# A change to a kernel

A Trainium2 kernel in raw Bass. Each change is traced through the code before it is run; then its result is given, and at the end why.

## The inputs

The reference program's inputs, by name, type and shape:

~~~text
L0_attn_x: float32 [8, 512, 128]
L0_attn_w_attn: float32 [128, 384]
L0_attn_b_attn: float32 [384]
L0_attn_w_proj: float32 [128, 128]
L0_attn_b_proj: float32 [128]
L0_ffn_router_w: float32 [128, 8]
L0_ffn_expert_bias: float32 [8]
L0_ffn_w1: float32 [8, 128, 128]
L0_ffn_w2: float32 [8, 128, 128]
L0_ffn_w3: float32 [8, 128, 128]
L0_ffn_sw1: float32 [128, 128]
L0_ffn_sw2: float32 [128, 128]
L0_ffn_sw3: float32 [128, 128]
~~~

## The kernel

This version passes the check below. Parts that the changes do not touch are left out, as marked.

~~~python
import concourse.bass as bass
from concourse import mybir
from contextlib import ExitStack
F32 = mybir.dt.float32
BF16 = mybir.dt.bfloat16
I32 = mybir.dt.int32
ALU = mybir.AluOpType
ACT = mybir.ActivationFunctionType
AX = mybir.AxisListType.X
B, T, C = 8, 512, 128
H = 16
HD = C // H
P = 128
QT = T // P
NT = B * QT
NE = 8
PARTS = 3
KROWS = PARTS * PARTS * HD
KTAU = KROWS + PARTS
ROWSETS = H * QT
CH = 4
TOP = 8
NJ = NE + 1
HALF = T // 2
TILES = 2 * NJ
LAG = 2
SLACK = -0.1
EARLY = 3
TAU_LATENCY = 8
TRANSPOSED_WAIT = 0.5
RELU = 0.6
BEHIND = 2
NORM = 2
SORT = 13
ROUTE = 19
MASKED = -1e30
EPS = 1e-5
SBANKS = 3
NEWTON = 24
FEW = 3
CLOSE = 3e-6
JOBS = 40
SCALE = 1.0 / float(HD) ** 0.5
class Batch:
    def __init__(self, n):
        self.n, self.pair, self.p = n, n // 2, n % 2
BATCHES = [Batch(n) for n in range(B)]
def tiles_of_transposed(g):
    for j in range(4):
        yield 0, [(j, 0)]
    for j in range(4):
        yield 1, [(j, 1), (j, 3)]
    for j in (0, 2):
        yield 2, [(j, 2), (j + 1, 2)]
class Order:
    PE = dict(up=0.85, down=0.43, transposed=0.22, turn_out=0.9, turn_x1=0.9, logits=1.7, project_x=0.9,
              project_qk=0.85, project_v=1.7, project_y=1.7, turn_gates=0.2, count_short=0.1, turn_tau=0.2)
    DVE = dict(sort=22.5, residual=2.2, sum_out=2.2, scale_x1=1.1, scale_out=1.1, flags=1.2, route=0.1, fix=1.3)
    SCORES_PE, SCORES_DVE = 0.054, 0.13
    SCORES_PE0, SCORES_DVE0 = 0.054, 0.27
    TIMES_V = (0.92, 0.92, 0.43)
    EXPERT_POOL = 1.48
    def __init__(self):
        self.items = []
        self.pe = self.dve = self.pool = self.act = 0.0
        self.relu = [0.0, 0.0]
        self.banks = [0.0] * SBANKS
        self.hidden = []
        self.batch, self.row = None, 0
    def add(self, kind, b, *args):
        if b is None:
            return
        self.items.append((kind, b) + args)
        if kind == "scores":
            keys = args[0] % QT + 1
            self.pe = max(self.pe, self.banks[0]) + self.SCORES_PE * keys + self.SCORES_PE0
            self.dve = max(self.dve, self.pe) + self.SCORES_DVE * keys + self.SCORES_DVE0
            self.banks = self.banks[1:] + [self.dve]
            return
        if kind == "up":
            self.pool = max(self.pool, self.pe + 1.4) + self.EXPERT_POOL
            self.hidden.append(self.pool)
        elif kind == "down":
            self.pe = max(self.pe, self.hidden.pop(0))
        elif kind == "transposed":
            self.pe = max(self.pe, self.relu[0])
            self.act = max(self.act, self.pe + TRANSPOSED_WAIT) + RELU
            self.relu = [self.relu[1], self.act]
        elif kind == "times_v":
            self.pe += self.TIMES_V[args[1]]
        self.pe += self.PE.get(kind, 0.0)
        self.dve += self.DVE.get(kind, 0.0)
    def scores_of(self, b):
        self.batch, self.row = b, 0
    def scores(self, n=1):
        for _ in range(n):
            if self.batch and self.row < ROWSETS:
                self.add("scores", self.batch, self.row)
                self.row += 1
                if self.row == ROWSETS:
                    self.add("sort", self.batch)
    def fill(self):
        ready = max(self.pe, self.relu[0]) + SLACK
        while self.batch and self.row < ROWSETS and self.banks[0] <= ready:
            self.scores()
            ready = max(self.pe, self.relu[0]) + SLACK
def schedule():
    def known(n):
        return BATCHES[n] if 0 <= n < B else None
    order = Order()
    add = order.add
    def project(b):
        yield add("project_x", b)
        yield add("project_qk", b, 0)
        yield add("project_qk", b, 1)
        yield add("project_v", b)
        add("second_parts", b)
        yield add("store_parts", b)
    def choose(b):
        yield add("turn_x1", b)
        yield None
        yield add("logits", b)
        yield None
        yield add("route", b, 0)
        add("route", b, 1)
        yield add("softmax", b)
        yield None
        for step in range(2, ROUTE):
            yield add("route", b, step)
        yield add("turn_gates", b)
    def experts(b):
        for j in range(TILES + LAG):
            if j < TILES:
                add("up", b, j)
            if j >= LAG:
                add("down", b, j - LAG)
            yield
# ... lines 138 to 155 left out
    for s in range(-1, B + 2):
# ... lines 157 to 159 left out
            expert = experts(o)
        if o and s < B:
            while order.pe < order.dve - EARLY and next(expert, True) is None:
                pass
        add("count_short", b)
        order.pe = max(order.pe, order.dve)
        add("residual", f)
        add("flags", b)
        next(expert, None)
        add("fix", b)
        order.pe = max(order.pe, order.dve)
        add("turn_tau", b)
        add("scale_x1", f)
        tau_sent = order.pe + TAU_LATENCY
        for _ in expert:
            order.fill()
        add("pad_v", b)
        add("load_residual", b)
        add("bias_residual", b)
        while b and c and order.pe < tau_sent and order.row < ROWSETS:
            order.scores()
        order.fill()
        add("copy_out", o)
        chosen, projected = choose(f), project(p)
        if s == B - 1:
            add("turn_out", o)
            add("sum_out", o)
            expert = experts(f)
            for n, _ in enumerate(attention(b)):
                if n == 30:
                    add("scale_out", o)
                next(chosen, None)
                if next(chosen, True):
                    next(expert, None)
        else:
            for n, _ in enumerate(attention(b)):
                order.fill()
# ... lines 197 to 215 left out
def program(nc, x, w_attn, b_attn, w_proj, b_proj, router_w, expert_bias, w1, w2, w3, sw1, sw2, sw3, out):
    q_parts = nc.dram_tensor("q_parts", (B, PARTS, C, T), BF16).ap()
    k_parts = nc.dram_tensor("k_parts", (B, PARTS, C, T), BF16).ap()
    gates_dram = nc.dram_tensor("gates_t", (NT * NE, P), F32).ap()
    ctx = ExitStack()
    with ctx:
        def sb(name, shape, dt=F32):
            return ctx.enter_context(nc.sbuf_tensor(name, shape, dt))
        def ps(name):
            return ctx.enter_context(nc.psum_tensor(name, [P, T], F32))
        def sem(name):
            return ctx.enter_context(nc.semaphore(name))
# ... lines 228 to 235 left out
        minus_half = sb("minus_half", [P, QT])
# ... lines 237 to 256 left out
        top = sb("top", [P, ROWSETS, CH, TOP])
# ... lines 258 to 273 left out
        fix_over2 = sb("fix_over2", [P, T], BF16)
        fix_open = sb("fix_open", [P, 1], BF16)
        open_i = sb("open_i", [1, 1], I32)
        tau_t = sb("tau_t", [ROWSETS, P])
        tau_rest = sb("tau_rest", [ROWSETS, P])
        tau_parts = sb("tau_parts", [ROWSETS, PARTS, P], BF16)
        y_sb = sb("y_sb", [P, T])
        x_res = sb("x_res", [P, QT, C])
        summed = sb("summed", [P, QT, C])
        stats = sb("stats", [P, QT, 6])
        moments = sb("moments", [P, QT, 2])
        shifted = sb("shifted", [P, QT])
        rstd = sb("rstd", [P, QT])
        x1 = [sb(f"x1_{i}", [P, QT, C]) for i in range(3)]
        x1_t = sb("x1_t", [P, T])
        score = sb("score", [P, QT, NE])
        biased = sb("biased", [P, QT, NE])
        equal = sb("equal", [P, QT, NE])
        chosen = [sb(f"chosen{k}", [P, QT, NE]) for k in range(2)]
        most = sb("most", [P, QT])
        gates = sb("gates", [P, QT, NE])
        g_t = sb("g_t", [QT * NE, P])
        gate = [sb(f"gate{i}", [P, QT // 2, NE, P]) for i in range(2)]
        silu = [sb(f"silu{i}", [P, HALF]) for i in range(2)]
        lin = [sb(f"lin{i}", [P, HALF]) for i in range(2)]
        hid = [sb(f"hid{i}", [P, HALF]) for i in range(LAG + 1)]
        o_t = sb("o_t", [P, T])
        f_summed = sb("f_summed", [P, QT, C])
        f_stats = sb("f_stats", [P, QT, 6])
        f_moments = sb("f_moments", [P, QT, 2])
        f_shifted = sb("f_shifted", [P, QT])
        f_rstd = sb("f_rstd", [P, QT])
        s_ps = [ps(f"s_ps{i}") for i in range(SBANKS)]
        t_ps = [ps(f"t_ps{i}") for i in range(2)]
        y_ps = ps("y_ps")
        misc = ps("misc")
        work = ps("work")
        consts = sem("consts")
        rows_of_ones = sem("rows_of_ones")
        v_zeroed = sem("v_zeroed")
        bias_scaled = sem("bias_scaled")
        first_loaded = sem("first_loaded")
        loaded = sem("loaded")
        x_loaded = sem("x_loaded")
# ... lines 318 to 347 left out
        residual_read = sem("residual_read")
        norm_step = sem("norm_step")
        var_shifted = sem("var_shifted")
        rstd_ready = sem("rstd_ready")
        x1_ready = sem("x1_ready")
        x1_turned = sem("x1_turned")
        x1_copied = sem("x1_copied")
        logits_ready = sem("logits_ready")
        route_step = sem("route_step")
        exped = sem("exped")
        gates_turned = sem("gates_turned")
        gates_copied = sem("gates_copied")
        gates_stored = sem("gates_stored")
        gate_loaded = [sem(f"gate_loaded{i}") for i in range(2)]
        up_ready = sem("up_ready")
        up_act = sem("up_act")
        gate_step = sem("gate_step")
        hid_ready = sem("hid_ready")
        down_done = sem("down_done")
        o_copied = sem("o_copied")
        o_turned = sem("o_turned")
        o_read = sem("o_read")
        f_norm_step = sem("f_norm_step")
        f_var_shifted = sem("f_var_shifted")
        f_rstd_ready = sem("f_rstd_ready")
        result_ready = sem("result_ready")
        sent = sem("sent")
        block = ctx.enter_context(nc.Block())
        items = schedule()
        CONSTS = 13
        LATER_LOADS = 11
        def each(eng, parts_of):
            for kind, b, *args in items:
                if kind in parts_of:
                    parts_of[kind](b, *args)
        def banks_of_experts(b):
            if b.n >= B - 2:
                return s_ps[0], s_ps[1], s_ps[2]
            return work, t_ps[0], t_ps[1]
        def flagged_tiles(eng, body):
            listed = eng.value_load(plan_i[0:1, 0:1], min_val=0, max_val=TOP)
            with eng.If(listed):
                with eng.Fori(0, listed) as i:
                    body(eng.value_load(list_i[0:1, bass.ds(i, 1)], min_val=0, max_val=ROWSETS - 1))
                more = eng.value_load(plan_i[0:1, 1:2], min_val=0, max_val=1)
                with eng.If(more):
                    with eng.Fori(0, ROWSETS) as r:
                        flag = eng.value_load(short_i[0:1, bass.ds(r, 1)], min_val=0, max_val=1)
                        with eng.If(flag):
                            body(r)
        def take_turn(eng, sem):
            eng.wait_ge(sem, 1)
            eng.sem_clear(sem)
        @block.sync
        def _(sp):
            def load_x(b):
                sp.dma_start(x_in[:], x[b.n].rearrange("(t p) c -> p t c", p=P)).then_inc(x_loaded, 16)
# ... lines 405 to 413 left out
            for dst, shared, routed in ((wu, sw1, w1), (wv, sw3, w3), (wd, sw2, w2)):
                sp.dma_start(dst[:, 0, :], shared).then_inc(loaded, 16)
                sp.dma_start(dst[:, 1:NJ, :], routed.rearrange("e p n -> p e n")).then_inc(loaded, 16)
            def project_x(b):
                if b.n + 1 < B:
                    sp.wait_ge(pre_ready, 4 * b.n + 1)
                    load_x(BATCHES[b.n + 1])
            def store_parts(b):
                for i in range(PARTS):
                    if i == 0:
                        sp.wait_ge(pre_act, 8 * b.n + 5)
                    elif i == 1:
                        sp.wait_ge(pre_act, 8 * b.n + 8)
                    else:
                        sp.wait_ge(pre_pool, 4 * b.n + 4)
                    for j, dst in enumerate((q_parts, k_parts)):
                        to = bass.AP(dst.tensor, (b.n * PARTS + i) * (C * T), [[T, H], [H * T, HD], [1, T]])
                        sp.dma_start(to, parts[j][:, i, :]).then_inc(stored, 16)
            def load_stacks(b):
# ... lines 433 to 439 left out
                for u in range(PARTS):
                    src = bass.AP(q_parts.tensor, base + u * C * T, [[0, PARTS], [H * T, HD], [1, H * T]])
                    sp.dma_start(q_st[p][24 * u:24 * u + 24, :], src).then_inc(stacks[p], 16)
                src = bass.AP(k_parts.tensor, base, [[0, PARTS], [H * T, PARTS * HD], [1, H * T]])
                sp.dma_start(k_st[p][0:KROWS, :], src).then_inc(stacks[p], 16)
            def turn_tau(b):
                sp.wait_ge(tau_pool, 2 * b.n + 2)
                for i in range(PARTS):
                    sp.dma_start(q_st[b.p][KROWS + i:KROWS + i + 1, :].rearrange("a (r t) -> a r t", t=P),
                                 tau_parts[:, i, :]).then_inc(tau_rows, 16)
            def load_residual(b):
                sp.wait_ge(residual_read, b.n)
                sp.dma_start(x_res[:], x[b.n].rearrange("(t p) c -> p t c", p=P)).then_inc(res_loaded, 16)
            def turn_gates(b):
                sp.wait_ge(gates_copied, b.n + 1)
                rows = QT * NE
                sp.dma_start(gates_dram[b.n * rows:(b.n + 1) * rows, :], g_t[:]).then_inc(gates_stored, 16)
                sp.wait_ge(gates_stored, 16 * b.n + 16)
                sp.wait_ge(hid_ready, TILES * b.n)
                for i in range(2):
                    size = rows // 2 * P
                    src = bass.AP(gates_dram.tensor, (2 * b.n + i) * size, [[0, P], [1, size]])
                    sp.dma_start(gate[i][:].rearrange("p t e n -> p (t e n)"), src).then_inc(gate_loaded[i], 16)
            def scale_out(b):
                sp.wait_ge(result_ready, b.n + 1)
                sp.dma_start(out[b.n].rearrange("(t p) c -> p t c", p=P), f_summed[:]).then_inc(sent, 16)
            each(sp, dict(project_x=project_x, store_parts=store_parts, load_stacks=load_stacks,
                          turn_tau=turn_tau, load_residual=load_residual, turn_gates=turn_gates,
# ... lines 468 to 470 left out
        def _(pool):
            nc.gpsimd.memset(ident[:], 0.0).then_inc(consts, 1)
            pool.wait_ge(consts, 1)
            nc.gpsimd.affine_select(out=ident[:], in_=ident[:], compare_op=ALU.not_equal, fill=1.0,
                                    base=0, pattern=[[-1, P]], channel_multiplier=1).then_inc(consts, 1)
            nc.gpsimd.memset(mask_q[:], 0.0).then_inc(consts, 1)
            nc.gpsimd.memset(restart[:], 1.0).then_inc(consts, 1)
            pool.wait_ge(consts, 4)
            nc.gpsimd.affine_select(out=mask_q[:], in_=mask_q[:], compare_op=ALU.is_ge, fill=MASKED,
                                    base=T - P, pattern=[[-1, 2 * T - P]],
                                    channel_multiplier=1).then_inc(consts, 1)
            nc.gpsimd.memset(restart[:, :, 0:1], 0.0).then_inc(consts, 1)
            nc.gpsimd.tensor_copy(ident16[:], ident[:]).then_inc(consts, 1)
            nc.gpsimd.memset(minus_half[:], -0.5).then_inc(consts, 1)
            nc.gpsimd.memset(ones_col[:], 1.0).then_inc(consts, 1)
            nc.gpsimd.memset(zeros[:], 0.0).then_inc(consts, 1)
            nc.gpsimd.iota(countdown[:], pattern=[[-1, ROWSETS]], base=ROWSETS, channel_multiplier=0,
                           allow_small_or_imprecise_dtypes=True).then_inc(consts, 1)
# ... lines 489 to 494 left out
            def project_qk(b, j):
                pool.wait_ge(pre_act, 8 * b.n + 3 + 2 * j)
                nc.gpsimd.tensor_tensor(rest[j][:], rest[j][:], parts[j][:, 0, :], ALU.subtract
                                        ).then_inc(pre_pool, 1)
            def second_parts(b):
                for j in range(2):
                    pool.wait_ge(pre_act, 8 * b.n + 7 + j)
                    nc.gpsimd.tensor_tensor(parts[j][:, 2, :], rest[j][:], parts[j][:, 1, :], ALU.subtract
                                            ).then_inc(pre_pool, 1)
            def turn_tau(b):
                pool.wait_ge(tau_act, 3 * b.n + 2)
                nc.gpsimd.tensor_tensor(tau_rest[:], tau_t[:], tau_parts[:, 0, :], ALU.subtract).then_inc(tau_pool, 1)
                pool.wait_ge(tau_act, 3 * b.n + 3)
                nc.gpsimd.tensor_tensor(tau_parts[:, 2, :], tau_rest[:], tau_parts[:, 1, :],
                                        ALU.subtract).then_inc(tau_pool, 1)
            def pad_v(b):
                if b.n == 0:
                    pool.wait_ge(v_zeroed, 1)
                    pool.wait_ge(loaded, LATER_LOADS * 16)
                pool.wait_ge(av_done, 12 * b.n)
                pool.wait_ge(pre_act, 8 * b.n + 6)
                for r in range(4):
                    dst = v_pad[:].rearrange("p k (j r) c -> p k j r c", r=4)[:, :, :, r, HD * r:HD * r + HD]
                    src = v_nat[b.n % 3][:].rearrange("p k (j r d) -> p k j r d", r=4, d=HD)[:, :, :, r, :]
                    bias = bias_v[:].rearrange("p (j r d) -> p j r d", r=4, d=HD)[:, :, r, :]
                    bias = bias.unsqueeze(1).broadcast_to([P, QT, 4, HD])
                    last = nc.gpsimd.tensor_tensor(dst, src, bias, ALU.add)
                last.then_inc(v_padded, 1)
            def bias_residual(b):
                pool.wait_ge(res_loaded, 16 * b.n + 16)
                nc.gpsimd.tensor_tensor(x_res[:], x_res[:], bias_y[:].unsqueeze(1).broadcast_to([P, QT, C]),
                                        ALU.add).then_inc(res_biased, 1)
            def mask(b, g, blk):
                pool.wait_ge(p_ready, JOBS * b.n + 10 * g + (4, 8, 10)[blk])
                for kt in ((0,), (1, 3), (2,))[blk]:
                    at = T - P if kt == 3 else 0
                    on_diagonal = p_t[blk][:, :, at:at + P]
                    last = nc.gpsimd.affine_select(out=on_diagonal, in_=on_diagonal, compare_op=ALU.is_ge,
                                                   fill=0.0, base=0, pattern=[[0, 4], [1, P]],
                                                   channel_multiplier=-1)
                last.then_inc(p_masked, 1)
            def one_over_deviation(b, step, moments, shifted, var_shifted, rstd, ready):
                pool.wait_ge(step, NORM * b.n + NORM)
                nc.gpsimd.tensor_scalar(shifted[:], moments[:, :, 1], EPS, None, ALU.add).then_inc(var_shifted, 1)
                pool.wait_ge(var_shifted, b.n + 1)
                nc.gpsimd.tensor_tensor(rstd[:], shifted[:], minus_half[:], ALU.pow).then_inc(ready, 1)
            def residual(b):
                one_over_deviation(b, norm_step, moments, shifted, var_shifted, rstd, rstd_ready)
            def sum_out(b):
                one_over_deviation(b, f_norm_step, f_moments, f_shifted, f_var_shifted, f_rstd, f_rstd_ready)
            def up(b, j):
                half, k, h = j // NJ, j % NJ, hid[j % (LAG + 1)]
                pool.wait_ge(up_act, 2 * TILES * b.n + 2 * j + 2)
                if b.n or j > LAG:
                    pool.wait_ge(down_done, TILES * b.n + j - LAG)
                product = nc.gpsimd.tensor_tensor(h[:], silu[j % 2][:], lin[j % 2][:], ALU.mult)
                if k:
                    product.then_inc(gate_step, 1)
                    pool.wait_ge(gate_step, 2 * NE * b.n + half * NE + k)
                    if k == 1:
                        pool.wait_ge(gate_loaded[half], 16 * b.n + 16)
                    h3 = h[:].rearrange("p (t n) -> p t n", n=P)
                    product = nc.gpsimd.tensor_tensor(h3, h3, gate[half][:, :, k - 1, :], ALU.mult)
                product.then_inc(hid_ready, 1)
            each(pool, dict(project_qk=project_qk, second_parts=second_parts, turn_tau=turn_tau,
                            pad_v=pad_v, bias_residual=bias_residual, mask=mask, residual=residual, sum_out=sum_out, up=up))
        @block.tensor
        def _(pe):
            pe.wait_ge(consts, 2)
            pe.wait_ge(first_loaded, 32)
            pe.sem_inc(s_free, SBANKS)
            pe.sem_inc(fix_done, 1)
            def project_x(b):
                pe.wait_ge(x_loaded, 16 * b.n + 16)
                if b.n:
                    pe.wait_ge(pre_act, 8 * b.n - 2)
                if b.n > 3:
                    pe.wait_ge(o_read, b.n - 3)
                for t in range(QT):
                    last = nc.tensor.transpose(work[:, t * P:(t + 1) * P], x_in[:, t, :], ident[:])
                last.then_inc(pre_ready, 1)
            def project_qk(b, j):
                pe.wait_ge(pre_act, 8 * b.n + 1 + 2 * j)
                nc.tensor.matmul(work[:], w_sb[:, j * C:(j + 1) * C], x_t[:], start=True, stop=True
                                 ).then_inc(pre_ready, 1)
            def project_v(b):
                pe.wait_ge(pre_act, 8 * b.n + 5)
                for t in range(QT):
                    last = nc.tensor.matmul(work[:, t * P:(t + 1) * P], x_t[:, t * P:(t + 1) * P],
                                            w_sb[:, 2 * C:3 * C], start=True, stop=True)
                last.then_inc(pre_ready, 1)
            def scores(b, r):
                p, h, qt = b.p, r // QT, r % QT
                if r == 0:
                    pe.wait_ge(stacks[p], 64 * b.pair + 64)
                    pe.wait_ge(consts, CONSTS)
                    pe.wait_ge(loaded, LATER_LOADS * 16)
                pe.wait_ge(s_free, ROWSETS * b.n + r + 1)
                bank = s_ps[(b.n * ROWSETS + r) % SBANKS]
                w = (qt + 1) * P
                nc.tensor.matmul(bank[:, 0:w], q_st[p][0:KROWS, h * T + qt * P:h * T + qt * P + P],
                                 k_st[p][0:KROWS, h * T:h * T + w], start=True, stop=False)
                nc.tensor.matmul(bank[:, w - P:w], ident16[:], mask_q[:, T - P:T], start=False, stop=True
                                 ).then_inc(s_ready, 1)
            def count_short(b):
                pe.wait_ge(tau_ready, b.n + 1)
                pe.wait_ge(residual_read, b.n)
                nc.tensor.matmul(misc[0:1, 0:ROWSETS], ones_col[:], short[:], start=True, stop=True
                                 ).then_inc(short_counted, 1)
            def fix(b):
                pe.wait_ge(flags_ready, b.n + 1)
                def scores_to_fix(r):
                    p = b.p
                    take_turn(pe, fix_done)
                    pe.wait_ge(y_copied, b.n)
                    nc.tensor.matmul(misc[:], q_st[p][0:KROWS, bass.ds(r * P, P)],
                                     k_st[p][0:KROWS, bass.ds(r // QT * T, T)], start=True, stop=False)
                    nc.tensor.matmul(misc[:], ident16[:], mask_q[:, bass.ds((QT - 1 - r % QT) * P, T)],
                                     start=False, stop=True).then_inc(fix_scores, 1)
                    take_turn(pe, fix_tried)
                    nc.tensor.matmul(y_ps[0:1, 0:1], fix_open[:], ones_col[:], start=True, stop=True
                                     ).then_inc(fix_counted, 1)
                flagged_tiles(pe, scores_to_fix)
            def turn_tau(b):
                pe.wait_ge(tau_final, b.n + 1)
                nc.tensor.transpose(misc[0:ROWSETS, 0:P], neg_tau[:], ident[:]).then_inc(tau_turned, 1)
# ... lines 621 to 636 left out
            def times_v(b, g, blk):
                pe.wait_ge(p_masked, 12 * b.n + 3 * g + blk + 1)
                if g == 0 and blk == 0:
                    pe.wait_ge(v_padded, b.n + 1)
                    pe.wait_ge(y_copied, b.n)
                for kt in ((0,), (1, 3), (2,))[blk]:
                    w, at = T - kt * P, 3 * P if kt == 3 else 0
                    for j in range(4):
                        last = nc.tensor.matmul(y_ps[32 * j:32 * j + 32, kt * P:T], v_pad[:, kt, 4 * j + g, :],
                                                p_t[blk][:, j, at:at + w],
                                                start=(g == 0 and blk == 0), stop=(g == 3 and blk == 2))
                last.then_inc(av_done, 1)
            def project_y(b):
                pe.wait_ge(y_copied, b.n + 1)
                pe.wait_ge(gates_copied, b.n)
                for t in range(QT):
                    last = nc.tensor.matmul(misc[:, t * P:(t + 1) * P], y_sb[:, t * P:(t + 1) * P], wp_sb[:],
                                            start=True, stop=True)
                last.then_inc(y_projected, 1)
            def turn_x1(b):
                pe.wait_ge(x1_ready, b.n + 1)
                if b.n + 1 < B:
                    pe.wait_ge(tau_act, 3 * (b.n + 1) + 2)
                for t in range(QT):
                    last = nc.tensor.transpose(misc[:, t * P:(t + 1) * P], x1[b.n % 3][:, t, :], ident[:])
                last.then_inc(x1_turned, 1)
            def logits(b):
                pe.wait_ge(x1_copied, b.n + 1)
                for t in range(QT):
                    last = nc.tensor.matmul(misc[:, t * NE:(t + 1) * NE], x1_t[:, t * P:(t + 1) * P], rw[:],
                                            start=True, stop=True)
                last.then_inc(logits_ready, 1)
            def turn_gates(b):
                pe.wait_ge(route_step, ROUTE * b.n + ROUTE)
                nc.tensor.transpose(misc[0:QT * NE, 0:P], gates[:].rearrange("p t e -> p (t e)"), ident[:]
                                    ).then_inc(gates_turned, 1)
            def up(b, j):
                half, k = j // NJ, j % NJ
                if j == 0 and b.n >= B - 2:
                    pe.wait_ge(s_free, ROWSETS * B + SBANKS)
                elif j == 0:
                    pe.wait_ge(o_read, b.n)
                    if b.n + 3 < B:
                        pe.wait_ge(pre_act, 8 * (b.n + 3) + 6)
                if j > 1:
                    pe.wait_ge(up_act, 2 * TILES * b.n + 2 * j - 2)
                bank = banks_of_experts(b)[j % 2]
                xs = x1_t[:, half * HALF:(half + 1) * HALF]
                nc.tensor.matmul(bank[:, 0:HALF], wu[:, k, :], xs, start=True, stop=True)
                nc.tensor.matmul(bank[:, HALF:T], wv[:, k, :], xs, start=True, stop=True).then_inc(up_ready, 1)
            def down(b, j):
                half, k = j // NJ, j % NJ
                pe.wait_ge(hid_ready, TILES * b.n + j + 1)
                if j == 0:
                    pe.wait_ge(o_copied, b.n)
                *_, o_ps = banks_of_experts(b)
                nc.tensor.matmul(o_ps[:, half * HALF:(half + 1) * HALF], wd[:, k, :], hid[j % (LAG + 1)][:],
                                 start=k == 0, stop=k == NJ - 1).then_inc(down_done, 1)
            def turn_out(b):
                pe.wait_ge(o_copied, b.n + 1)
                pe.wait_ge(o_read, b.n)
                for t in range(QT):
                    last = nc.tensor.transpose(work[:, t * P:(t + 1) * P], o_t[:, t * P:(t + 1) * P], ident[:])
                last.then_inc(o_turned, 1)
# ... lines 701 to 705 left out
        def _(act):
            act.wait_ge(first_loaded, 32)
            nc.scalar.mul(bias_qk[:, 0:1], bias_qk[:, 0:1], SCALE).then_inc(bias_scaled, 1)
            act.wait_ge(bias_scaled, 1)
            def project_x(b):
                act.wait_ge(pre_ready, 4 * b.n + 1)
                nc.scalar.copy(x_t[:], work[:]).then_inc(pre_act, 1)
            def project_qk(b, j):
                act.wait_ge(pre_ready, 4 * b.n + 2 + j)
                if j == 0:
                    act.wait_ge(stored, 96 * b.n)
                scale = SCALE if j == 0 else 1.0
                for dst in (rest[j][:], parts[j][:, 0, :]):
                    nc.scalar.activation(dst, work[:], ACT.Identity, bias=bias_qk[:, j:j + 1], scale=scale
                                         ).then_inc(pre_act, 1)
            def project_v(b):
                act.wait_ge(pre_ready, 4 * b.n + 4)
                if b.n > 2:
                    act.wait_ge(v_padded, b.n - 2)
                nc.scalar.copy(v_nat[b.n % 3][:].rearrange("p t c -> p (t c)"), work[:]).then_inc(pre_act, 1)
            def second_parts(b):
                for j in range(2):
                    act.wait_ge(pre_pool, 4 * b.n + j + 1)
                    nc.scalar.copy(parts[j][:, 1, :], rest[j][:]).then_inc(pre_act, 1)
            def turn_tau(b):
                act.wait_ge(tau_turned, b.n + 1)
                act.wait_ge(tau_pool, 2 * b.n)
                nc.scalar.copy(tau_t[:], misc[0:ROWSETS, 0:P]).then_inc(tau_act, 1)
                act.wait_ge(tau_rows, 48 * b.n)
                nc.scalar.copy(tau_parts[:, 0, :], misc[0:ROWSETS, 0:P]).then_inc(tau_act, 1)
                act.wait_ge(tau_pool, 2 * b.n + 1)
                nc.scalar.copy(tau_parts[:, 1, :], tau_rest[:]).then_inc(tau_act, 1)
            def transposed(b, n, g, blk, tiles):
                if b.n or g:
                    act.wait_ge(av_done, 12 * b.n + 3 * g + blk - 2)
                act.wait_ge(t_ready, JOBS * b.n + n + 1)
                j = tiles[0][0]
                if blk == 2:
                    dst, src = p_t[2][:, j:j + 2, :], t_ps[n % 2][:].rearrange("p (a n) -> p a n", a=2)
                else:
                    dst, src = p_t[blk][:, j, :], t_ps[n % 2][:]
                nc.scalar.activation(dst, src, ACT.Relu).then_inc(p_ready, 1)
            def copy_y(b):
                act.wait_ge(av_done, 12 * b.n + 12)
                act.wait_ge(y_projected, b.n)
                nc.scalar.copy(y_sb[:], y_ps[:]).then_inc(y_copied, 1)
            def turn_x1(b):
                act.wait_ge(x1_turned, b.n + 1)
                act.wait_ge(up_ready, TILES * b.n)
                nc.scalar.copy(x1_t[:], misc[:]).then_inc(x1_copied, 1)
            def softmax(b):
                act.wait_ge(route_step, ROUTE * b.n + 2)
                nc.scalar.activation(score[:], score[:], ACT.Exp).then_inc(exped, 1)
            def turn_gates(b):
                act.wait_ge(gates_turned, b.n + 1)
                act.wait_ge(gates_stored, 16 * b.n)
                nc.scalar.copy(g_t[:], misc[0:QT * NE, 0:P]).then_inc(gates_copied, 1)
            def up(b, j):
                act.wait_ge(up_ready, TILES * b.n + j + 1)
                if b.n or j > 1:
                    act.wait_ge(hid_ready, TILES * b.n + j - 1)
                bank = banks_of_experts(b)[j % 2]
                nc.scalar.activation(silu[j % 2][:], bank[:, 0:HALF], ACT.Silu).then_inc(up_act, 1)
                nc.scalar.copy(lin[j % 2][:], bank[:, HALF:T]).then_inc(up_act, 1)
            def copy_out(b):
                *_, o_ps = banks_of_experts(b)
                act.wait_ge(down_done, TILES * b.n + TILES)
                act.wait_ge(o_turned, b.n)
                nc.scalar.copy(o_t[:], o_ps[:]).then_inc(o_copied, 1)
            each(act, dict(project_x=project_x, project_qk=project_qk, project_v=project_v,
                           second_parts=second_parts, turn_tau=turn_tau, transposed=transposed,
                           copy_y=copy_y, turn_x1=turn_x1, softmax=softmax, turn_gates=turn_gates, up=up,
                           copy_out=copy_out))
        @block.vector
        def _(dve):
            for i in range(2):
                nc.vector.memset(k_st[i][64:96, :], 1.0).then_inc(rows_of_ones, 1)
            nc.vector.memset(v_pad[:], 0.0).then_inc(v_zeroed, 1)
            dve.wait_ge(consts, CONSTS)
            dve.wait_ge(loaded, LATER_LOADS * 16)
            def chain(sem, b, per):
                n = [0]
                def link(ins):
                    n[0] += 1
                    assert n[0] <= per
                    ins.then_inc(sem, 1)
                    dve.wait_ge(sem, per * b.n + n[0])
                return link
            def scores(b, r):
                dve.wait_ge(s_ready, ROWSETS * b.n + r + 1)
                w = (r % QT + 1) * P
                chunks = s_ps[(b.n * ROWSETS + r) % SBANKS][:, 0:w].rearrange("p (n c) -> p c n", c=CH)
                for k in range(CH):
                    last = nc.vector.max(top[:, r, k, :], chunks[:, k, :])
                last.then_inc(s_free, 1)
            def by_rows(ap):
                return ap.rearrange("p (r i) -> p r i", i=2 * TOP)
            def every_row(table):
                return table[:].unsqueeze(1).broadcast_to([P, ROWSETS, 2 * TOP])
            def thresholds(b):
                link = chain(sort_step, b, SORT)
                dve.wait_ge(s_free, ROWSETS * b.n + SBANKS + ROWSETS)
                def exchange(dst, src, size, stride, count):
                    s = src[:, 0:count].rearrange("p (g a s) -> p g a s", a=2, s=stride)
                    d = dst[:, 0:count].rearrange("p (g a s) -> p g a s", a=2, s=stride)
                    nc.vector.tensor_tensor(d[:, :, 0, :], s[:, :, 0, :], s[:, :, 1, :], ALU.max)
                    link(nc.vector.tensor_tensor(d[:, :, 1, :], s[:, :, 0, :], s[:, :, 1, :], ALU.min))
                pairs = top[:].rearrange("p r (m a) i -> p (r m) a i", a=2)
                merged = m_a[:].rearrange("p (g a i) -> p g a i", a=2, i=TOP)
                nc.vector.tensor_tensor(merged[:, :, 0, :], pairs[:, :, 0, :], pairs[:, :, 1, ::-1], ALU.max)
                link(nc.vector.tensor_tensor(merged[:, :, 1, :], pairs[:, :, 0, :], pairs[:, :, 1, ::-1], ALU.min))
                exchange(m_b, m_a, TOP, 4, ROWSETS * CH * TOP)
                exchange(m_a, m_b, TOP, 2, ROWSETS * CH * TOP)
                exchange(m_b, m_a, TOP, 1, ROWSETS * CH * TOP)
# ... lines 820 to 838 left out
                nc.vector.tensor_tensor(short[:], last_kept[:], tau[:], ALU.is_gt).then_inc(tau_ready, 1)
            def flags(b):
                link = chain(flag_step, b, 3)
                dve.wait_ge(short_counted, b.n + 1)
# ... lines 843 to 853 left out
            def newton_step():
                nc.vector.scalar_tensor_tensor(out=fix_over[:], in0=misc[:], scalar=fix_tau[:, 0:1], in1=zeros[:],
                                               op0=ALU.subtract, op1=ALU.max, accum_out=fix_sum[:, 0:1])
                nc.vector.tensor_scalar(fix_over2[:], misc[:], fix_tau[:, 0:1], 0.0,
                                        ALU.is_gt, ALU.add, accum_out=fix_sum[:, 1:2])
                dve.drain()
                nc.vector.reciprocal(fix_sum[:, 1:2], fix_sum[:, 1:2])
                nc.vector.tensor_scalar(fix_sum[:, 0:1], fix_sum[:, 0:1], 1.0, None, ALU.subtract)
                dve.drain()
                nc.vector.scalar_tensor_tensor(out=fix_tau[:], in0=fix_sum[:, 0:1], scalar=fix_sum[:, 1:2],
                                               in1=fix_tau[:], op0=ALU.mult, op1=ALU.add)
                dve.drain()
            def fix(r):
                nc.vector.tensor_copy(fix_tau[:], tau[:, bass.ds(r, 1)])
                take_turn(dve, fix_scores)
# ... lines 869 to 882 left out
            def fix_thresholds(b):
                flagged_tiles(dve, fix)
                nc.vector.tensor_scalar(neg_tau[:], tau[:], -1.0, None, ALU.mult).then_inc(tau_final, 1)
            def normalise_moments(link, total, stats, moments):
                for t in range(QT):
                    last = nc.vector.bn_stats(stats[:, t, :], total[:, t, :])
                link(last)
                for t in range(QT):
                    last = nc.vector.bn_aggr(moments[:, t, :], stats[:, t, :])
                link(last)
            def residual(b):
                dve.wait_ge(y_projected, b.n + 1)
                dve.wait_ge(res_biased, b.n + 1)
                nc.vector.tensor_tensor(summed[:], misc[:].rearrange("p (t c) -> p t c", c=C), x_res[:],
                                        ALU.add).then_inc(residual_read, 1)
                dve.wait_ge(residual_read, b.n + 1)
                normalise_moments(chain(norm_step, b, NORM), summed, stats, moments)
            def scale_x1(b):
                dve.wait_ge(rstd_ready, b.n + 1)
                for t in range(QT):
                    last = nc.vector.tensor_scalar(x1[b.n % 3][:, t, :], summed[:, t, :],
                                                   moments[:, t, 0:1], rstd[:, t:t + 1], ALU.subtract, ALU.mult)
                last.then_inc(x1_ready, 1)
                dve.wait_ge(x1_ready, b.n + 1)
            logits_ps = misc[:, 0:QT * NE].rearrange("p (t e) -> p t e", e=NE)
            def over_experts(ap):
                return ap.unsqueeze(2).broadcast_to([P, QT, NE])
            def over_tiles(ap):
                return ap.unsqueeze(1).broadcast_to([P, QT, NE])
            def route(b, step):
                dve.wait_ge(route_step, ROUTE * b.n + step)
                if step == 0:
                    dve.wait_ge(logits_ready, b.n + 1)
                    ins = nc.vector.tensor_reduce(most[:], logits_ps, AX, ALU.max)
                elif step == 1:
                    ins = nc.vector.tensor_tensor(score[:], logits_ps, over_experts(most[:]), ALU.subtract)
                elif step == 2:
                    dve.wait_ge(exped, b.n + 1)
                    ins = nc.vector.tensor_reduce(most[:], score[:], AX, ALU.add)
                elif step == 3:
                    ins = nc.vector.reciprocal(most[:], most[:])
                elif step == 4:
                    ins = nc.vector.tensor_tensor(score[:], score[:], over_experts(most[:]), ALU.mult)
                elif step == 5:
# ... lines 927 to 933 left out
                elif step in (9, 15):
                    ins = nc.vector.tensor_reduce(most[:], equal[:], AX, ALU.max)
                elif step in (10, 16):
                    ins = nc.vector.tensor_tensor(chosen[step // 16][:], equal[:], over_experts(most[:]),
                                                  ALU.is_equal)
                elif step == 11:
                    ins = nc.vector.scalar_tensor_tensor(out=biased[:], in0=chosen[0][:], scalar=MASKED,
                                                         in1=biased[:], op0=ALU.mult, op1=ALU.add)
                elif step == 17:
                    ins = nc.vector.tensor_tensor(gates[:], chosen[0][:], chosen[1][:], ALU.add)
                else:
                    ins = nc.vector.tensor_tensor(gates[:], gates[:], score[:], ALU.mult)
                ins.then_inc(route_step, 1)
            def sum_out(b):
                dve.wait_ge(o_turned, b.n + 1)
                dve.wait_ge(sent, 16 * b.n)
                nc.vector.tensor_tensor(f_summed[:], work[:].rearrange("p (t c) -> p t c", c=C), x1[b.n % 3][:],
                                        ALU.add).then_inc(o_read, 1)
                dve.wait_ge(o_read, b.n + 1)
                normalise_moments(chain(f_norm_step, b, NORM), f_summed, f_stats, f_moments)
            def scale_out(b):
                dve.wait_ge(f_rstd_ready, b.n + 1)
                for t in range(QT):
                    last = nc.vector.tensor_scalar(f_summed[:, t, :], f_summed[:, t, :], f_moments[:, t, 0:1],
                                                   f_rstd[:, t:t + 1], ALU.subtract, ALU.mult)
                last.then_inc(result_ready, 1)
                dve.wait_ge(result_ready, b.n + 1)
            each(dve, dict(scores=scores, sort=thresholds, flags=flags, fix=fix_thresholds, residual=residual,
                           scale_x1=scale_x1, route=route, sum_out=sum_out,
                           scale_out=scale_out))
_INS = ["L0_attn_x", "L0_attn_w_attn", "L0_attn_b_attn", "L0_attn_w_proj", "L0_attn_b_proj",
        "L0_ffn_router_w", "L0_ffn_expert_bias", "L0_ffn_w1", "L0_ffn_w2", "L0_ffn_w3",
        "L0_ffn_sw1", "L0_ffn_sw2", "L0_ffn_sw3"]
def kernel(**inputs):
    import numpy as _np
    import concourse.bacc as _bacc
    from concourse import mybir as _mybir
    from concourse.bass_utils import run_bass_kernel_spmd as _run
    nc = _bacc.Bacc("TRN2", target_bir_lowering=False, num_devices=1)
    arrays, args = {}, []
    for name in _INS:
        a = _np.ascontiguousarray(inputs[name])
        arrays[f"in_{name}"] = a
        args.append(nc.dram_tensor(f"in_{name}", a.shape, _mybir.dt.from_np(a.dtype), kind="ExternalInput").ap())
    args.append(nc.dram_tensor("out_0", (B, T, C), _mybir.dt.float32, kind="ExternalOutput").ap())
# ... lines 979 to 982 left out
~~~

## The check

Each version is built for the chip and then run in the instruction-level simulator with its race detector on. The run must end, and the outputs must be finite and agree with the reference within bounds. A version can fail by a data race, a semaphore race, a deadlock, NaN or inf, wrong values, a read of memory that it has not written, or a refusal by the build. The simulator fills memory that was never written with NaN and refuses most reads of bytes that still belong to an earlier tile.

## Change 1, to the kernel above

~~~diff
--- before.py
+++ after.py
@@ -55,7 +55,7 @@
 class Order:
     PE = dict(up=0.85, down=0.43, transposed=0.22, turn_out=0.9, turn_x1=0.9, logits=1.7, project_x=0.9,
               project_qk=0.85, project_v=1.7, project_y=1.7, turn_gates=0.2, count_short=0.1, turn_tau=0.2)
-    DVE = dict(sort=22.5, residual=2.2, sum_out=2.2, scale_x1=1.1, scale_out=1.1, flags=1.2, route=0.1, fix=1.3)
+    DVE = dict(sort=22.5, residual=2.2, sum_out=2.2, flags=1.2, route=0.1, fix=1.3)
     SCORES_PE, SCORES_DVE = 0.054, 0.13
     SCORES_PE0, SCORES_DVE0 = 0.054, 0.27
     TIMES_V = (0.92, 0.92, 0.43)
@@ -169,10 +169,10 @@
         add("fix", b)
         order.pe = max(order.pe, order.dve)
         add("turn_tau", b)
-        add("scale_x1", f)
         tau_sent = order.pe + TAU_LATENCY
         for _ in expert:
             order.fill()
+        add("scale_x1", f)
         add("pad_v", b)
         add("load_residual", b)
         add("bias_residual", b)
@@ -283,6 +283,7 @@
         stats = sb("stats", [P, QT, 6])
         moments = sb("moments", [P, QT, 2])
         shifted = sb("shifted", [P, QT])
+        minus_mean = sb("minus_mean", [P, QT])
         rstd = sb("rstd", [P, QT])
         x1 = [sb(f"x1_{i}", [P, QT, C]) for i in range(3)]
         x1_t = sb("x1_t", [P, T])
@@ -302,6 +303,7 @@
         f_stats = sb("f_stats", [P, QT, 6])
         f_moments = sb("f_moments", [P, QT, 2])
         f_shifted = sb("f_shifted", [P, QT])
+        f_minus_mean = sb("f_minus_mean", [P, QT])
         f_rstd = sb("f_rstd", [P, QT])
         s_ps = [ps(f"s_ps{i}") for i in range(SBANKS)]
         t_ps = [ps(f"t_ps{i}") for i in range(2)]
@@ -362,6 +364,7 @@
         up_ready = sem("up_ready")
         up_act = sem("up_act")
         gate_step = sem("gate_step")
+        product_ready = sem("product_ready")
         hid_ready = sem("hid_ready")
         down_done = sem("down_done")
         o_copied = sem("o_copied")
@@ -533,29 +536,38 @@
                                                    fill=0.0, base=0, pattern=[[0, 4], [1, P]],
                                                    channel_multiplier=-1)
                 last.then_inc(p_masked, 1)
-            def one_over_deviation(b, step, moments, shifted, var_shifted, rstd, ready):
+            def one_over_deviation(b, step, moments, shifted, minus_mean, var_shifted, rstd, ready):
                 pool.wait_ge(step, NORM * b.n + NORM)
                 nc.gpsimd.tensor_scalar(shifted[:], moments[:, :, 1], EPS, None, ALU.add).then_inc(var_shifted, 1)
-                pool.wait_ge(var_shifted, b.n + 1)
-                nc.gpsimd.tensor_tensor(rstd[:], shifted[:], minus_half[:], ALU.pow).then_inc(ready, 1)
+                nc.gpsimd.tensor_scalar(minus_mean[:], moments[:, :, 0], -1.0, None, ALU.mult).then_inc(var_shifted, 1)
+                pool.wait_ge(var_shifted, 3 * b.n + 2)
+                nc.gpsimd.tensor_tensor(rstd[:], shifted[:], minus_half[:], ALU.pow).then_inc(var_shifted, 1)
+                pool.wait_ge(var_shifted, 3 * b.n + 3)
+                nc.gpsimd.tensor_tensor(minus_mean[:], minus_mean[:], rstd[:], ALU.mult).then_inc(ready, 1)
             def residual(b):
-                one_over_deviation(b, norm_step, moments, shifted, var_shifted, rstd, rstd_ready)
+                one_over_deviation(b, norm_step, moments, shifted, minus_mean, var_shifted, rstd, rstd_ready)
             def sum_out(b):
-                one_over_deviation(b, f_norm_step, f_moments, f_shifted, f_var_shifted, f_rstd, f_rstd_ready)
+                one_over_deviation(b, f_norm_step, f_moments, f_shifted, f_minus_mean, f_var_shifted, f_rstd,
+                                   f_rstd_ready)
             def up(b, j):
                 half, k, h = j // NJ, j % NJ, hid[j % (LAG + 1)]
-                pool.wait_ge(up_act, 2 * TILES * b.n + 2 * j + 2)
-                if b.n or j > LAG:
-                    pool.wait_ge(down_done, TILES * b.n + j - LAG)
-                product = nc.gpsimd.tensor_tensor(h[:], silu[j % 2][:], lin[j % 2][:], ALU.mult)
+                if b.n < B - 2:
+                    pool.wait_ge(up_act, 2 * TILES * b.n + 2 * j + 2)
+                    if b.n or j > LAG:
+                        pool.wait_ge(down_done, TILES * b.n + j - LAG)
+                    product = nc.gpsimd.tensor_tensor(h[:], silu[j % 2][:], lin[j % 2][:], ALU.mult)
+                    product.then_inc(gate_step if k else hid_ready, 1)
+                    if k:
+                        pool.wait_ge(gate_step, 2 * NE * b.n + half * NE + k)
+                else:
+                    pool.wait_ge(product_ready, TILES * (b.n - (B - 2)) + j + 1)
+                    if k == 0:
+                        pool.sem_inc(hid_ready, 1)
                 if k:
-                    product.then_inc(gate_step, 1)
-                    pool.wait_ge(gate_step, 2 * NE * b.n + half * NE + k)
                     if k == 1:
                         pool.wait_ge(gate_loaded[half], 16 * b.n + 16)
                     h3 = h[:].rearrange("p (t n) -> p t n", n=P)
-                    product = nc.gpsimd.tensor_tensor(h3, h3, gate[half][:, :, k - 1, :], ALU.mult)
-                product.then_inc(hid_ready, 1)
+                    nc.gpsimd.tensor_tensor(h3, h3, gate[half][:, :, k - 1, :], ALU.mult).then_inc(hid_ready, 1)
             each(pool, dict(project_qk=project_qk, second_parts=second_parts, turn_tau=turn_tau,
                             pad_v=pad_v, bias_residual=bias_residual, mask=mask, residual=residual, sum_out=sum_out, up=up))
         @block.tensor
@@ -767,6 +779,19 @@
                 bank = banks_of_experts(b)[j % 2]
                 nc.scalar.activation(silu[j % 2][:], bank[:, 0:HALF], ACT.Silu).then_inc(up_act, 1)
                 nc.scalar.copy(lin[j % 2][:], bank[:, HALF:T]).then_inc(up_act, 1)
+            def normalise(dst, src, minus_mean, rstd, ready):
+                for t in range(QT):
+                    last = nc.scalar.activation(dst[:, t, :], src[:, t, :], ACT.Identity,
+                                                bias=minus_mean[:, t:t + 1], scale=rstd[:, t:t + 1])
+                last.then_inc(ready, 1)
+            def scale_x1(b):
+                act.wait_ge(rstd_ready, b.n + 1)
+                if b.n > 2:
+                    act.wait_ge(o_read, b.n - 2)
+                normalise(x1[b.n % 3], summed, minus_mean, rstd, x1_ready)
+            def scale_out(b):
+                act.wait_ge(f_rstd_ready, b.n + 1)
+                normalise(f_summed, f_summed, f_minus_mean, f_rstd, result_ready)
             def copy_out(b):
                 *_, o_ps = banks_of_experts(b)
                 act.wait_ge(down_done, TILES * b.n + TILES)
@@ -774,13 +799,14 @@
                 nc.scalar.copy(o_t[:], o_ps[:]).then_inc(o_copied, 1)
             each(act, dict(project_x=project_x, project_qk=project_qk, project_v=project_v,
                            second_parts=second_parts, turn_tau=turn_tau, transposed=transposed,
-                           copy_y=copy_y, turn_x1=turn_x1, softmax=softmax, turn_gates=turn_gates, up=up,
+                           scale_x1=scale_x1, scale_out=scale_out, copy_y=copy_y, turn_x1=turn_x1, softmax=softmax, turn_gates=turn_gates, up=up,
                            copy_out=copy_out))
         @block.vector
         def _(dve):
             for i in range(2):
                 nc.vector.memset(k_st[i][64:96, :], 1.0).then_inc(rows_of_ones, 1)
             nc.vector.memset(v_pad[:], 0.0).then_inc(v_zeroed, 1)
+            nc.vector.memset(top[:, 0:ROWSETS:QT, CH - 1, :], MASKED)
             dve.wait_ge(consts, CONSTS)
             dve.wait_ge(loaded, LATER_LOADS * 16)
             def chain(sem, b, per):
@@ -794,9 +820,9 @@
             def scores(b, r):
                 dve.wait_ge(s_ready, ROWSETS * b.n + r + 1)
                 w = (r % QT + 1) * P
-                chunks = s_ps[(b.n * ROWSETS + r) % SBANKS][:, 0:w].rearrange("p (n c) -> p c n", c=CH)
-                for k in range(CH):
-                    last = nc.vector.max(top[:, r, k, :], chunks[:, k, :])
+                count = CH if r % QT else CH - 1
+                for k in range(count):
+                    last = nc.vector.max(top[:, r, k, :], s_ps[(b.n * ROWSETS + r) % SBANKS][:, k:w:count])
                 last.then_inc(s_free, 1)
             def by_rows(ap):
                 return ap.rearrange("p (r i) -> p r i", i=2 * TOP)
@@ -893,17 +919,11 @@
             def residual(b):
                 dve.wait_ge(y_projected, b.n + 1)
                 dve.wait_ge(res_biased, b.n + 1)
+                dve.wait_ge(x1_ready, b.n)
                 nc.vector.tensor_tensor(summed[:], misc[:].rearrange("p (t c) -> p t c", c=C), x_res[:],
                                         ALU.add).then_inc(residual_read, 1)
                 dve.wait_ge(residual_read, b.n + 1)
                 normalise_moments(chain(norm_step, b, NORM), summed, stats, moments)
-            def scale_x1(b):
-                dve.wait_ge(rstd_ready, b.n + 1)
-                for t in range(QT):
-                    last = nc.vector.tensor_scalar(x1[b.n % 3][:, t, :], summed[:, t, :],
-                                                   moments[:, t, 0:1], rstd[:, t:t + 1], ALU.subtract, ALU.mult)
-                last.then_inc(x1_ready, 1)
-                dve.wait_ge(x1_ready, b.n + 1)
             logits_ps = misc[:, 0:QT * NE].rearrange("p (t e) -> p t e", e=NE)
             def over_experts(ap):
                 return ap.unsqueeze(2).broadcast_to([P, QT, NE])
@@ -951,16 +971,14 @@
                                         ALU.add).then_inc(o_read, 1)
                 dve.wait_ge(o_read, b.n + 1)
                 normalise_moments(chain(f_norm_step, b, NORM), f_summed, f_stats, f_moments)
-            def scale_out(b):
-                dve.wait_ge(f_rstd_ready, b.n + 1)
-                for t in range(QT):
-                    last = nc.vector.tensor_scalar(f_summed[:, t, :], f_summed[:, t, :], f_moments[:, t, 0:1],
-                                                   f_rstd[:, t:t + 1], ALU.subtract, ALU.mult)
-                last.then_inc(result_ready, 1)
-                dve.wait_ge(result_ready, b.n + 1)
+            def up(b, j):
+                if b.n >= B - 2:
+                    dve.wait_ge(up_act, 2 * TILES * b.n + 2 * j + 2)
+                    dve.wait_ge(down_done, TILES * b.n + j - LAG)
+                    product = nc.vector.tensor_tensor(hid[j % (LAG + 1)][:], silu[j % 2][:], lin[j % 2][:], ALU.mult)
+                    product.then_inc(product_ready, 1)
             each(dve, dict(scores=scores, sort=thresholds, flags=flags, fix=fix_thresholds, residual=residual,
-                           scale_x1=scale_x1, route=route, sum_out=sum_out,
-                           scale_out=scale_out))
+                           route=route, sum_out=sum_out, up=up))
 _INS = ["L0_attn_x", "L0_attn_w_attn", "L0_attn_b_attn", "L0_attn_w_proj", "L0_attn_b_proj",
         "L0_ffn_router_w", "L0_ffn_expert_bias", "L0_ffn_w1", "L0_ffn_w2", "L0_ffn_w3",
         "L0_ffn_sw1", "L0_ffn_sw2", "L0_ffn_sw3"]
~~~

### Trace

1. Inventory, in diff order.
 - `Order.DVE` loses two costs, which moves only the modelled schedule.
 - `add("scale_x1", f)` moves behind the expert loop.
 - New SBUF tensors `minus_mean`, `f_minus_mean`, each `[P, 4]`; new semaphore `product_ready`.
 - `one_over_deviation`: four Pool instructions, `var_shifted` now 3 per batch.
 - Pool `up`: the old route for batches 0..5; for 6 and 7 it waits on `product_ready`, and k = 0 becomes `pool.sem_inc(hid_ready, 1)`.
 - ACT gains `scale_x1` and `scale_out`; DVE loses both.
 - DVE memsets `top[:, 0:64:4, 3, :]`; `scores` uses three chunks for r % 4 == 0.
 - DVE `residual` waits on `x1_ready`; DVE gains `up`, writing `hid` for batches 6 and 7.

2. Normalisation on Pool. Batch 0: the first two operations raise `var_shifted` to 2, the wait is `3 * b.n + 2` = 2, the pow makes 3, the wait is 3, and the product increments `ready`. Batch 7: waits 23 and 24. Both adds must have completed to meet 2, so `shifted` and the first `minus_mean` are written before their reads. `ready` follows a wait on the pow, so `rstd` is complete too. The result is x·rstd − mean·rstd, the same function as before. Counts close.

3. Is `minus_mean` or `summed` overwritten while ACT reads? DVE `residual(b)` now has `dve.wait_ge(x1_ready, b.n)`, so ACT's `scale_x1(b-1)` is finished before `summed` changes. Pool's rewrite follows `norm_step`, hence that same wait. For the output side, DVE `sum_out(b)` waits `sent, 16 * b.n`; `sent` follows SP's wait on `result_ready`, hence ACT's reads. Both close.

4. Is `x1[b.n % 3]` free when ACT writes it? At b = 3 the wait is `o_read` ≥ 1, so `sum_out(0)` has read slot 0. At b = 7 it is 5, meaning batch 4, the same slot 1. PE's transposes of the old slot finished before ACT's earlier `turn_x1`, which waited on `x1_turned`. The new `x1` reaches DVE through `o_copied`, `turn_out` and `o_turned`, with ACT's `copy_out(b)` behind its `scale_x1(b)` in strict FIFO. Closed.

5. ACT operands: `bias=minus_mean[:, t:t + 1]` and `scale=rstd[:, t:t + 1]` are per-partition `[128,1]` pointers, a form the Trainium skill's ScalarE page gives. Source and destination are SBUF fp32. In `scale_out` they are the same access pattern, element for element. Legal.

6. Scores. For r % 4 == 0, w = 128 and the slices `k:128:3` hold 43, 43 and 42 elements; each exceeds 8. For r % 4 == 1, `k:256:4` holds 64 elements, exactly the old chunk k. Slot 3 of the first kind is never rewritten by a printed line and holds -1e30 from the memset. The memset has no increment, but the sort waits on `s_free` increments from later DVE instructions in the same FIFO queue. Sorted constants merge as the already masked values do. The formation of `last_kept` is left out and is not judged.

7. DVE `up`, batch 6. j = 0: `up_act` ≥ 218, `down_done` ≥ 106. Tile 15 of batch 5 was the last user of `hid[0]`, and its down gives 16 of 18, so 90 + 16 = 106. j = 3: `down_done` ≥ 109, so down 0 is done and slot 0 is free. j = 17: 123, so down 14 is done, slot 2. The counts agree.

8. Can DVE block there for ever? The list adds `up` j, then `down` j-2. DVE's `up` j needs down j-3, added one trip earlier, and ACT's pair for j, which needs PE's `up` j and tile j-2. Every dependency is earlier in the list or within the same item. The left-out schedule lines are not judged; nothing printed makes a cycle.

9. `product_ready`: at b = 6, j = 0 Pool waits 1; at j = 17, 18; at b = 7, j = 0, 19. DVE adds one per tile. Each gate product thus follows DVE's write of `hid`. `gate_step` stops at batch 5, where its counts are unchanged. Closed.

10. Does the bare `sem_inc` keep `hid_ready` in order? Take b = 6 at the half boundary. Tile 8 has k = 8: Pool waits `product_ready` ≥ 9 and issues the in-place gate multiply on `hid[2]` with `.then_inc(hid_ready, 1)`. Tile 9 has k = 0: Pool waits `product_ready` ≥ 10, then runs `pool.sem_inc(hid_ready, 1)`. Nothing between them waits for the multiply. The Trainium skill's PSUM page says, under engine versus sequencer instructions, that semaphore operations run on the sequencer, which waits only for earlier instructions to be dispatched; such an increment is no completion signal.

11. Could something else order tile 8's multiply before that increment? DVE's product 9 waits `up_act` ≥ 236 and `down_done` ≥ 115, which is down 6. ACT's `up` 9 waits `hid_ready` ≥ 116, tiles 0 to 7 of the batch. PE's `up` 9 waits `up_act` ≥ 232, tile 7. None needs tile 8's multiply. So `product_ready` can be 10 with the multiply in flight.

12. Consequence: `hid_ready` is 116 after tile 7. PE's `down(b, 8)` waits `108 + 8 + 1` = 117. Either the multiply's completion or tile 9's sequencer increment can bring 117. In the second case PE may read `hid[2]` while Pool writes it. ACT's `up` 10 waits on 117 too and is equally ambiguous, though its buffers were released by DVE's product 8. In the old code both increments were attached to Pool engine instructions.

13. Other k = 0 tiles. For b = 6, j = 0 the earlier increments are batch 5's; PE's `down(5, 17)` waits on 108 before `up(6, 0)`, so they are ordered. The same holds for b = 7, j = 0 behind `down(6, 17)`. Batch 7, j = 9 repeats the fault with `hid_ready` 135. The two new SBUF tensors hold 32 bytes per partition.

14. Weighing. The moved normalisation, three-chunk maxima and DVE slot counts close. The one fault is the unattached increment of `hid_ready`, first at batch 6, tile 9: a wait for 117 that two unordered increments can meet. A data race on `hid[2]` follows from it, but the semaphore is its origin and is met first. The doubt is whether the simulator treats a sequencer increment on Pool as ordered behind the engine work; the code itself gives no such order. Forecast: a semaphore race.

Verdict before the run: it fails with a semaphore race (chance of passing: 32 in 100).

### Result

The version failed with a semaphore race.

~~~text
SemaphoreRace: Pool (I-1364) increments semaphore 157:hid_ready from 117 to 118 and is not ordered after PE (I-6444)'s wait for it >= 117, which can be met by Pool (I-1362) (incremented it to 117) and also by this update: on hardware the wait may pass after either.
~~~

## Trying a fix

Steps 10 to 12 found it. The message's 117 is PE's wait in `down(6, 8)`; Pool's I-1362 is tile 8's gate multiply, raising `hid_ready` to 117, and I-1364 is tile 9's bare `pool.sem_inc`, raising it to 118. That increment must wait for the multiply.

~~~diff
--- before.py
+++ after.py
@@ -563,4 +563,5 @@
                     pool.wait_ge(product_ready, TILES * (b.n - (B - 2)) + j + 1)
                     if k == 0:
+                        pool.wait_ge(hid_ready, TILES * b.n + j)
                         pool.sem_inc(hid_ready, 1)
                 if k:
~~~

Before tile 9 of batch 6 Pool now waits for 108 + 9 = 117, so its increment follows every increment that PE's wait counts. Batch 7, tile 9 waits for 135, and the tiles 0 for 108 and 126, in the same way. Pool waits only for its own earlier work, so no cycle arises. The remaining risk is a fault that this one hid, in the final outputs or in left-out lines; passing is likely. Chance of passing: 85 in 100.

The patched version passed the check.

The run confirms that the race on `hid_ready` is gone and that no further fault shows in the check; the patched version was not run on a chip. The patch cures the fault: the bare increment now follows the multiply's completion. It gives up only Pool's running ahead of the preceding gate multiply at tile 9 of batches 6 and 7. The one line mends both of these; by step 13 the tiles 0 were already ordered and did not need it. DVE's products stay.

## Why change 1 failed

A wait is safe against an increment that it did not count if that increment is ordered after the wait or after the increments that it counted. The message applies this rule; tile 9's bare increment met neither condition. Before the change, completion of Pool's engine instructions raised every count of `hid_ready`. By the Trainium skill's PSUM page a chip would be exposed too: PE could read `hid[2]` while Pool still multiplies it (not run).

The trace in hindsight. The forecast of a semaphore race was right and by the true cause. Steps 10 to 12 decided it, and their counts hold. One wording is false: step 2 says "Both adds must have completed", but the second operation is `ALU.mult` by -1.0; the count of 2 stands. The result settles step 14's doubt: the checker does not order the sequencer increment behind Pool's engine work. Step 6 left `last_kept` and step 8 left schedule lines unjudged; the patched version passed with both unchanged.

To carry over. When a semaphore increment moves from an engine instruction to a bare `sem_inc`, check, for each wait that does not count it, that it is ordered after that wait or after the increments that the wait counts; a wait in its own queue for the earlier increments is one way. Then test each consumer's threshold against the increments that could arrive in the other order.
